# A change to a kernel

A Trainium2 kernel in Tile for eight cores. Each change is traced through the code before it is run; then its result is given, and at the end why.

## The inputs

From the reference program:

~~~python
kernel_name = 'mk_seq_postln_d1_jaxref_r4_fb3145'
~~~

The reference program's inputs, by name, type and shape, before any split over the cores:

~~~text
L0_attn_hidden_states: bfloat16 [8, 2048, 256]
L0_attn_in_proj_w: bfloat16 [1024, 256]
L0_attn_conv1d_w: bfloat16 [512, 4]
L0_attn_conv1d_b: bfloat16 [512]
L0_attn_x_proj_w: bfloat16 [48, 512]
L0_attn_dt_proj_w: bfloat16 [512, 16]
L0_attn_dt_proj_b: bfloat16 [512]
L0_attn_A_log: bfloat16 [512, 16]
L0_attn_D_param: bfloat16 [512]
L0_attn_out_proj_w: bfloat16 [256, 512]
L0_ffn_gate_w: bfloat16 [8, 256]
L0_ffn_ln_w: bfloat16 [256]
L0_ffn_ln_b: bfloat16 [256]
L0_ffn_fc1s: bfloat16 [8, 1024, 256]
L0_ffn_b1s: bfloat16 [8, 1024]
L0_ffn_fc2s: bfloat16 [8, 256, 1024]
L0_ffn_b2s: bfloat16 [8, 256]
~~~

## The kernel

This version passes the check below.

~~~python
from concourse import mybir
import concourse.bass as bass
from concourse.libnrt import PhysicalAddress, get_dma_mask_from_physical, logical_to_physical_core_id
from concourse.masks import make_identity
from concourse.kernels.custom_comms.mesh import tile_mesh_allgather_device, tile_mesh_alltoall_device
F32 = mybir.dt.float32
BF = mybir.dt.bfloat16
I32 = mybir.dt.int32
AF = mybir.ActivationFunctionType
OP = mybir.AluOpType
AX = mybir.AxisListType
ET = mybir.EngineType
PSUM = bass.MemoryType.PSUM
DRAM = bass.MemoryType.DRAM
L, DM, DI, NS = 2048, 256, 512, 16
T = 1024
NCH = T // 128
NE, FF, CAP = 8, 1024, 32
KTOP = 2048.0
EPS = 1e-5
NTH = 7
BASE, SIZE = (0, 12), (12, 4)
GROUPS = [list(range(8))]
def input_shard_spec():
    return {"L0_attn_hidden_states": (("core_a", "core_b", "hbm"), None, None)}
def kernel(tc, ins, outs):
    nc = tc.nc
    I = {k[3:]: v for k, v in ins.items()}
    hid = I["attn_hidden_states"][0]
    with tc.tile_pool(name="const", bufs=1) as cp, tc.tile_pool(name="dram", bufs=1, space=DRAM) as dp:
        ident = cp.tile([128, 128], BF, name="ident")
        make_identity(nc, ident[:])
        xr = cp.tile([128, 16, 264], F32, name="xr")
        yb = cp.tile([128, 16, 256], BF, name="yb")
        st = cp.tile([128, 16, 2], F32, name="st")
        qv = cp.tile([128, 16, 8], F32, name="qv")
        sc = cp.tile([128, 16, 8], F32, name="sc")
        gsb = cp.tile([128, 8], F32, name="gsb")
        ones = cp.tile([128, 128], BF, name="ones")
        nc.vector.memset(ones[:], 1.0)
        mhalf = cp.tile([128, NCH], F32, name="mhalf")
        nc.gpsimd.memset(mhalf[:], -0.5)
        def rsqrt(out, v):
            n = out.shape[1]
            nc.gpsimd.tensor_scalar(out, v, EPS, None, OP.add)
            nc.gpsimd.tensor_tensor(out, out, mhalf[:, 0:n].unsqueeze(2), OP.pow)
        iot = cp.tile([128, CAP, 8], BF, name="iot")
        nc.gpsimd.iota(iot[:], [[1, CAP], [0, 8]], base=0, channel_multiplier=0, allow_small_or_imprecise_dtypes=True)
        tri = cp.tile([128, 128], BF, name="tri")
        nc.gpsimd.affine_select(tri[:], ones[:], pattern=[[1, 128]], compare_op=OP.is_gt, fill=0.0, base=0, channel_multiplier=-1)
        onef = cp.tile([128, 128], F32, name="onef")
        nc.gpsimd.memset(onef[:], 1.0)
        jt, j78, kt, th0, dt8 = (cp.tile([128, NTH], F32, name=k) for k in ("jt", "j78", "kt", "th0", "dt8"))
        for j in range(NTH):
            nc.gpsimd.memset(jt[:, j:j + 1], j + 1.0)
            nc.gpsimd.memset(j78[:, j:j + 1], (j + 1.0) * 7.0 / 8.0)
            nc.gpsimd.memset(kt[:, j:j + 1], 16384.0 - (KTOP if j < 4 else 2 * KTOP))
            nc.gpsimd.memset(th0[:, j:j + 1], 8.0 ** -(j + 1))
            nc.gpsimd.memset(dt8[:, j:j + 1], 8.0 ** -(j + 1) - (8.0 ** -(j + 2) if j < NTH - 1 else 0.0))
        fc1d = dp.tile([8, 128, 2, 1024], BF, name="fc1d")
        fc2d = dp.tile([8, 128, 8, 256], BF, name="fc2d")
        def ln1(h):
            sl = slice(h * NCH, (h + 1) * NCH)
            m, v = st[:, sl, 0:1], st[:, sl, 1:2]
            q, w1, q2, nb, q22, nb2 = (qv[:, sl, i:i + 1] for i in range(6))
            V = nc.vector
            B3 = [128, NCH, 8]
            lt = sc[:, sl, :]
            V.tensor_tensor(lt, gsb[:].unsqueeze(1).broadcast_to(B3), m.broadcast_to(B3), OP.mult)
            V.tensor_tensor(lt, xr[:, sl, 256:264], lt, OP.subtract)
            V.tensor_tensor(lt, lt, q.broadcast_to(B3), OP.mult)
            V.tensor_reduce(w1, lt, AX.X, OP.max)
            V.tensor_tensor(lt, lt, w1.broadcast_to(B3), OP.subtract)
            nc.scalar.activation(lt, lt, AF.Exp)
            V.tensor_reduce(w1, lt, AX.X, OP.add)
            V.reciprocal(w1, w1)
            V.tensor_tensor(lt, lt, w1.broadcast_to(B3), OP.mult)
            yield
            V.tensor_tensor(w1, q, q, OP.mult)
            V.tensor_tensor(w1, w1, v, OP.mult)
            rsqrt(w1, w1)
            yield
            yield
            yield
            V.tensor_tensor(q2, q, w1, OP.mult)
            V.scalar_tensor_tensor(nb, m, -1.0, q2, OP.mult, OP.mult)
            V.tensor_scalar(q22, q, 2.0, None, OP.mult)
            V.scalar_tensor_tensor(nb2, m, -1.0, q22, OP.mult, OP.mult)
            yield
            for c in range(h * NCH, (h + 1) * NCH):
                nc.scalar.activation(yb[:, c, :], xr[:, c, 0:256], AF.Identity, bias=qv[:, c, 3:4], scale=qv[:, c, 2:3])
                nc.scalar.activation(xr[:, c, 0:256], xr[:, c, 0:256], AF.Identity, bias=qv[:, c, 5:6], scale=qv[:, c, 4:5])
                yield
        with tc.tile_pool(name="mw", bufs=1) as mw, \
             tc.tile_pool(name="mm", bufs=2) as mm, \
             tc.tile_pool(name="mps", bufs=2, space=PSUM) as ps, \
             tc.tile_pool(name="yps", bufs=1, space=PSUM) as yps:
            winT = mw.tile([128, 2, 1024], BF, name="winT")
            nc.sync.dma_start_transpose(out=winT[:, :, 0:512], in_=I["attn_in_proj_w"][0:512, :])
            hTs = []
            for h in range(2):
                hT = mm.tile([128, 2, T], BF, name="hT")
                hTs.append(hT)
            nc.sync.dma_start_transpose(out=hTs[0][:], in_=hid[0:T, :])
            nc.sync.dma_start_transpose(out=winT[:, :, 512:1024], in_=I["attn_in_proj_w"][512:1024, :])
            xpT = mw.tile([128, 4, 48], BF, name="xpT")
            nc.sync.dma_start_transpose(out=xpT[:], in_=I["attn_x_proj_w"][:, :])
            wo = mw.tile([128, 4, 272], BF, name="wo")
            nc.sync.dma_start_transpose(out=wo[:, :, 0:256], in_=I["attn_out_proj_w"][:, :])
            nc.sync.dma_start_transpose(out=hTs[1][:], in_=hid[T:2 * T, :])
            cwb = mw.tile([128, 4, 4], BF, name="cwb")
            nc.scalar.dma_start(out=cwb[:], in_=I["attn_conv1d_w"].rearrange("(t p) k -> p t k", p=128))
            vb = mw.tile([128, 3, 4], BF, name="vb")
            with nc.allow_non_contiguous_dma(reason="small vectors"):
                for i, k in enumerate(("attn_conv1d_b", "attn_dt_proj_b", "attn_D_param")):
                    nc.scalar.dma_start(out=vb[:, i, :], in_=I[k].rearrange("(t p) -> p t", p=128))
            dtwn = mw.tile([128, 4, 16], BF, name="dtwn")
            nc.scalar.dma_start(out=dtwn[:], in_=I["attn_dt_proj_w"].rearrange("(t p) k -> p t k", p=128))
            alb = mw.tile([128, 4, 16], BF, name="alb")
            nc.scalar.dma_start(out=alb[:], in_=I["attn_A_log"].rearrange("(t p) k -> p t k", p=128))
            gwn = mw.tile([8, 256], BF, name="gwn")
            nc.scalar.dma_start(out=gwn[:], in_=I["ffn_gate_w"][:, :])
            won = mm.tile([128, 2, 1024], BF, name="wst", bufs=1)[:, :, 0:512]
            nc.scalar.dma_start(out=won, in_=I["attn_out_proj_w"].rearrange("(k p) d -> p k d", p=128))
            cwf = mw.tile([128, 4, 4], F32, name="cwf")
            nc.vector.tensor_copy(cwf[:], cwb[:])
            dgw = mw.tile([128, 4, 4, 128], BF, name="dgw")
            for d in range(1, 4):
                for k in range(4):
                    nc.vector.tensor_scalar(dgw[:, d, k, :], ident[:], cwf[:, d, k:k + 1], None, OP.mult)
            vf = mw.tile([128, 3, 4], F32, name="vf")
            nc.vector.tensor_copy(vf[:], vb[:])
            negA = mw.tile([128, 4, 16], F32, name="negA")
            nc.scalar.activation(negA[:], alb[:], AF.Exp)
            nc.vector.tensor_scalar(negA[:], negA[:], -1.0, None, OP.mult)
            dgD = mw.tile([128, 4, 128], BF, name="dgD")
            dtwT = mw.tile([16, 512], BF, name="dtwT")
            gT = mw.tile([128, 2, 8], BF, name="gT")
            xcar = mw.tile([128, 4, 3], BF, name="xcar")
            hcar = mw.tile([128, 64], F32, name="hcar")
            crow = [dp.tile([16, T], BF, name=f"crow{h}") for h in range(2)]
            def warm_up():
                warm = ps.tile([128, 512], F32, name="warm", tag="misc")
                for i in range(40):
                    nc.tensor.matmul(warm[:, 0:128], ident[:], ident[:], start=True, stop=True)
            def setup_small():
                tp = ps.tile([128, 512], BF, name="tp", tag="misc")
                for d in range(4):
                    nc.tensor.transpose(tp[0:16, d * 128:(d + 1) * 128], dtwn[:, d, :], ident[:])
                nc.vector.tensor_copy(dtwT[:], tp[0:16, 0:512])
            def setup_gate():
                for k in range(4):
                    nc.gpsimd.tensor_scalar(dgw[:, 0, k, :], ident[:], cwf[:, 0, k:k + 1], None, OP.mult)
                for d in range(4):
                    nc.gpsimd.tensor_scalar(dgD[:, d, :], ident[:], vf[:, 2, d:d + 1], None, OP.mult)
                tp = ps.tile([128, 512], BF, name="tp", tag="misc")
                for k in range(2):
                    nc.tensor.transpose(tp[:, k * 8:(k + 1) * 8], gwn[:, k * 128:(k + 1) * 128], ident[0:8, 0:8])
                nc.vector.tensor_copy(gT[:], tp[:, 0:16].rearrange("p (k e) -> p k e", k=2))
                tg = ps.tile([128, 512], F32, name="tg", tag="misc")
                for d in range(4):
                    for k in range(2):
                        nc.tensor.matmul(tg[:, d * 8:(d + 1) * 8], won[:, k, d * 128:(d + 1) * 128], gT[:, k, :], start=(k == 0), stop=(k == 1))
                for k in range(2):
                    nc.tensor.matmul(tg[:, 32:40], ones[:], gT[:, k, :], start=(k == 0), stop=(k == 1))
                nc.vector.tensor_copy(wo[:, :, 256:264], tg[:, 0:32].rearrange("p (k e) -> p k e", k=4))
                nc.vector.tensor_copy(gsb[:], tg[:, 32:40])
            S = {}
            def proj(wide, fill, evac):
                if wide:
                    p = ps.tile([128, T], F32, name="bu")
                    for nb in range(2):
                        fill(p[:, nb * 512:(nb + 1) * 512], nb)
                    evac(p[:], slice(0, T))
                else:
                    for nb in range(2):
                        p = ps.tile([128, 512], F32, name="p", tag="misc")
                        fill(p[:], nb)
                        evac(p[:], slice(nb * 512, (nb + 1) * 512))
                        if nb == 0:
                            yield 0
            def prologue(h):
                hT = hTs[h]
                direct = h == 0
                A = nc.scalar
                xpre = mm.tile([128, 4, T + 4], BF, name="xpre", bufs=1)
                if h == 0:
                    nc.vector.memset(xpre[:, :, 0:3], 0.0)
                else:
                    A.copy(xpre[:, :, 0:3], xcar[:])
                for et in range(4):
                    def fill(p, nb):
                        for k in range(2):
                            nc.tensor.matmul(p, winT[:, k, et * 128:(et + 1) * 128], hT[:, k, nb * 512:(nb + 1) * 512], start=(k == 0), stop=(k == 1))
                    def evac(p, sl):
                        A.copy(xpre[:, et, 3 + sl.start:3 + sl.stop], p)
                    yield from proj(direct, fill, evac)
                    if not direct:
                        yield 0
                if h == 0:
                    nc.vector.tensor_copy(xcar[:], xpre[:, :, T:T + 3])
                us, szs, deltas, xdts, dgB = [], [], [], [], []
                def do_conv(d):
                    u = mm.tile([128, T], BF, name="u", bufs=7)
                    us.append(u)
                    def fill(p, nb):
                        for k in range(4):
                            nc.tensor.matmul(p, dgw[:, d, k, :], xpre[:, d, k + nb * 512:k + nb * 512 + 512], start=(k == 0), stop=(k == 3))
                    def evac(p, sl):
                        A.activation(u[:, sl], p, AF.Silu if direct else AF.Identity, bias=vf[:, 0, d:d + 1])
                    yield from proj(direct, fill, evac)
                def conv_by_taps(d):
                    u = mm.tile([128, T], BF, name="u", bufs=7)
                    us.append(u)
                    acc = mm.tile([128, T], F32, name="dA", bufs=4)
                    nc.vector.tensor_scalar(acc[:], xpre[:, d, 0:T], cwf[:, d, 0:1], vf[:, 0, d:d + 1], OP.mult, OP.add)
                    for k in range(1, 4):
                        nc.vector.scalar_tensor_tensor(acc[:], xpre[:, d, k:k + T], cwf[:, d, k:k + 1], acc[:], OP.mult, OP.add)
                    return u, acc
                def do_z(d):
                    sz = mm.tile([128, T], BF, name="sz", bufs=6)
                    szs.append(sz)
                    def fill(p, nb):
                        for k in range(2):
                            nc.tensor.matmul(p, winT[:, k, 512 + d * 128:512 + (d + 1) * 128], hT[:, k, nb * 512:(nb + 1) * 512], start=(k == 0), stop=(k == 1))
                    def evac(p, sl):
                        A.copy(sz[:, sl], p)
                    yield from proj(False, fill, evac)
                def silus(ts):
                    for t in ts:
                        A.activation(t[:], t[:], AF.Silu)
                if direct:
                    setup_small()
                    u, acc = conv_by_taps(0)
                    for d in range(1, 4):
                        yield from do_conv(d)
                        if d == 1:
                            A.activation(u[:], acc[:], AF.Silu)
                else:
                    for d in range(3):
                        yield from do_conv(d)
                        yield (0, 0, 42)[d]
                    silus(us[0:2])
                    yield 0
                    yield from do_conv(3)
                    yield 46
                    silus(us[2:4])
                    yield 47
                xd = mm.tile([48, T], BF, name="xd", bufs=1)
                def fill(p, nb):
                    for d in range(4):
                        nc.tensor.matmul(p[0:48, :], xpT[:, d, :], us[d][:, nb * 512:(nb + 1) * 512], start=(d == 0), stop=(d == 3))
                def evac(p, sl):
                    if h == 0:
                        for nb in range(2):
                            nc.vector.tensor_copy(xd[:, nb * 512:(nb + 1) * 512], p[0:48, nb * 512:(nb + 1) * 512])
                    else:
                        A.copy(xd[:, sl], p[0:48, :])
                yield from proj(direct, fill, evac)
                if not direct:
                    yield 0
                nc.sync.dma_start(out=crow[h][:], in_=xd[32:48, :])
                bt = mm.tile([128, NCH, 16, 2], BF, name="bt", bufs=2)
                p = ps.tile([128, 512], F32, name="p", tag="misc")
                for c in range(NCH):
                    for d in range(4):
                        nc.tensor.matmul(p[:, c * 16:(c + 1) * 16], us[d][:, c * 128:(c + 1) * 128], xpT[:, d, 16:32], start=(d == 0), stop=(d == 3))
                A.copy(bt[:], p[:, 0:NCH * 16].rearrange("p (c n) -> p c n", n=16).unsqueeze(3).broadcast_to([128, NCH, 16, 2]))
                if not direct:
                    yield 0
                def do_dt(d, now=False):
                    dl = mm.tile([128, T], F32, name="dl", bufs=6)
                    deltas.append(dl)
                    def fill(p, nb):
                        nc.tensor.matmul(p, dtwT[:, d * 128:(d + 1) * 128], xd[0:16, nb * 512:(nb + 1) * 512], start=True, stop=True)
                    def evac(p, sl):
                        A.activation(dl[:, sl], p, AF.Softplus if now else AF.Identity, bias=vf[:, 1, d:d + 1])
                    yield from proj(now, fill, evac)
                def first_xdt():
                    xdt = mm.tile([128, T], BF, name="xdt")
                    nc.vector.tensor_tensor(xdt[:], deltas[0][:], us[0][:], OP.mult)
                    xt = mm.tile([128, NCH, 128], BF, name="xt", bufs=6)
                    tp = ps.tile([128, NCH, 128], BF, name="tp", tag="misc")
                    for c in range(NCH):
                        nc.tensor.transpose(tp[:, c, :], xdt[:, c * 128:(c + 1) * 128], ident[:])
                    nc.vector.tensor_copy(xt[:], tp[:])
                    xdts.append(xt)
                part = {}
                def do_xdt(d, q):
                    if q == 0:
                        part[d] = mm.tile([128, T], BF, name="xdt")
                    sl = slice(q * T // 4, (q + 1) * T // 4)
                    nc.gpsimd.tensor_tensor(part[d][:, sl], deltas[d][:, sl], us[d][:, sl], OP.mult)
                    if q == 3:
                        xt = mm.tile([128, NCH, 128], BF, name="xt", bufs=6)
                        nc.sync.dma_start_transpose(out=xt[:], in_=part.pop(d)[:])
                        xdts.append(xt)
                def do_dgB(n):
                    t = mm.tile([128, NCH, 128], BF, name="dgB", bufs=17)
                    D4 = [128, NCH, 64, 2]
                    nc.vector.tensor_tensor(t[:].rearrange("p c (t i) -> p c t i", i=2), ident[:].rearrange("p (t i) -> p t i", i=2).unsqueeze(1).broadcast_to(D4), bt[:, :, n, :].unsqueeze(2).broadcast_to(D4), OP.mult)
                    dgB.append(t)
                S[h] = (us, szs, deltas, xdts, dgB, do_dgB, do_xdt)
                def plus(ds):
                    for d in ds:
                        A.activation(deltas[d][:], deltas[d][:], AF.Softplus)
                if direct:
                    yield from do_dt(0, True)
                    do_dgB(0)
                    first_xdt()
                    do_dgB(1)
                    yield 1
                    yield from do_dt(1)
                    yield 0
                    setup_gate()
                    yield 0
                    plus([1])
                    yield 6
                    yield from do_z(0)
                    yield 0
                    yield from do_z(1)
                    yield 11
                    silus(szs[0:2])
                    yield 13
                    yield from do_dt(2)
                    yield 0
                    yield from do_dt(3)
                    yield 17
                    plus([2, 3])
                    yield 20
                    yield from do_z(2)
                    yield 0
                    yield from do_z(3)
                    yield 25
                    silus(szs[2:4])
                else:
                    yield from do_dt(0)
                    yield 0
                    yield from do_dt(1)
                    yield 55
                    plus([0, 1])
                    yield 57
                    yield from do_z(0)
                    yield 0
                    yield from do_z(1)
                    yield 62
                    silus(szs[0:2])
                    yield 64
                    yield from do_dt(2)
                    yield 0
                    yield from do_dt(3)
                    yield 69
                    plus([2, 3])
                    yield 76
                    yield from do_z(2)
                    yield 0
                    yield from do_z(3)
                    yield 81
                    silus(szs[2:4])
            def outproj(h, ozs):
                hT = hTs[h]
                for c in range(NCH):
                    if h == 1 and c % 2 == 1:
                        p = ps.tile([128, T], F32, name="bu")
                    else:
                        p = ps.tile([128, 512], F32, name="p", tag="misc")
                    sl = slice(c * 128, (c + 1) * 128)
                    for k in range(2):
                        nc.tensor.matmul(p[:, k * 128:(k + 1) * 128], hT[:, k, sl], ident[:], start=(k == 0), stop=False)
                    for k in range(2):
                        nc.tensor.matmul(p[:, 256:264], hT[:, k, sl], gT[:, k, :], start=False, stop=False)
                    for d in range(4):
                        nc.tensor.matmul(p[:, 0:264], ozs[d][:, sl], wo[:, d, 0:264], start=False, stop=(d == 3))
                    cg = h * NCH + c
                    nc.scalar.copy(xr[:, cg, :], p[:, 0:264])
                    b6 = mm.tile([128, 6], F32, name="b6")
                    nc.vector.bn_stats(b6[:], p[:, 0:256])
                    nc.vector.bn_aggr(st[:, cg, :], b6[:])
                    if h == 0 and c % 4 == 3:
                        rsqrt(qv[:, cg - 3:cg + 1, 0:1], st[:, cg - 3:cg + 1, 1:2])
                    elif h == 1 and c % 2 == 1:
                        rsqrt(qv[:, cg - 1:cg + 1, 0:1], st[:, cg - 1:cg + 1, 1:2])
                    yield
                yield
                yield
            def stage_weights():
                for e in range(8):
                    s1 = mm.tile([128, 2, 1024], BF, name="wst", bufs=1)
                    nc.sync.dma_start_transpose(out=s1[:], in_=I["ffn_fc1s"][e])
                    yield
                    nc.sync.dma_start(out=fc1d[e], in_=s1[:])
                    yield
                    s2 = mm.tile([128, 8, 256], BF, name="wst", bufs=1)
                    nc.sync.dma_start_transpose(out=s2[:], in_=I["ffn_fc2s"][e])
                    yield
                    nc.sync.dma_start(out=fc2d[e], in_=s2[:])
                    yield
            OZ = [[], []]
            live = {}
            def feed(i):
                h, d, n = i // 64, i // 16 % 4, i % 16
                us, szs, deltas, xdts, dgB, do_dgB, _ = S[h]
                cb = mm.tile([128, T], BF, name="cb", bufs=3)
                nc.sync.dma_start(out=cb[:], in_=crow[h][n:n + 1, :].partition_broadcast(128))
                dA = mm.tile([128, T], F32, name="dA", bufs=4)
                nc.scalar.activation(dA[:], deltas[d][:], AF.Exp, scale=negA[:, d, n:n + 1])
                live[i] = [cb, dA]
            def fill(i):
                h, d, n = i // 64, i // 16 % 4, i % 16
                xdts, dgB = S[h][3], S[h][4]
                bu = ps.tile([128, T], F32, name="bu")
                for c in range(NCH):
                    nc.tensor.matmul(bu[:, c * 128:(c + 1) * 128], xdts[d][:, c, :], dgB[n][:, c, :], start=True, stop=True)
                live[i].append(bu)
            def scan(i):
                h, j = i // 64, i % 64
                cb, dA, bu = live[i]
                hh = mm.tile([128, T], BF, name="hh", bufs=3)
                nc.vector.tensor_tensor_scan(hh[:], dA[:], bu[:], 0.0 if h == 0 else hcar[:, j:j + 1], OP.mult, OP.add)
                if h == 0:
                    nc.gpsimd.tensor_copy(hcar[:, j:j + 1], hh[:, T - 1:T])
                gg = mm.tile([128, T], BF, name="gg", bufs=3)
                (nc.vector if i == 127 else nc.gpsimd).tensor_tensor(gg[:], hh[:], cb[:], OP.mult)
                live[i] = gg
            def gather_y(i):
                h, d, n = i // 64, i // 16 % 4, i % 16
                us, szs = S[h][0], S[h][1]
                if n == 0:
                    live["y"] = yps.tile([128, T], F32, name="y")
                y, gg = live["y"], live.pop(i)
                for nb in range(2):
                    nc.tensor.matmul(y[:, nb * 512:(nb + 1) * 512], ident[:], gg[:, nb * 512:(nb + 1) * 512], start=(n == 0), stop=(n == 15))
                if n == 10:
                    for nb in range(2):
                        nc.tensor.matmul(y[:, nb * 512:(nb + 1) * 512], dgD[:, d, :], us[d][:, nb * 512:(nb + 1) * 512], start=False, stop=False)
                if n == 15:
                    oz = mm.tile([128, T], BF, name="oz", bufs=4)
                    for sl in ([slice(0, 512), slice(512, T)] if i == 127 else [slice(0, T)]):
                        nc.vector.tensor_tensor(oz[:, sl], szs[d][:, sl], y[:, sl], OP.mult)
                    OZ[h].append(oz)
            def step(g):
                if g is not None:
                    next(g, None)
            def tail0():
                yield from outproj(0, OZ[0])
                yield from ln1(0)
            XDT = {(0, 1): 5, (0, 2): 19, (0, 3): 27, (1, 0): 56, (1, 1): 62, (1, 2): 72, (1, 3): 82}
            with tc.manual_schedule(engines={ET.Activation, ET.PE, ET.DVE, ET.Pool, ET.SP}):
                pro0, pro1, wts, t0 = prologue(0), prologue(1), stage_weights(), tail0()
                warm_up()
                hold0 = next(pro0)
                feed(0)
                feed(1)
                fill(0)
                hold = 27
                for i in range(130):
                    if i + 2 < 16:
                        S[0][5](i + 2)
                    if 51 <= i < 67:
                        S[1][5](i - 51)
                    if i + 2 < 128:
                        feed(i + 2)
                    if i + 1 < 128:
                        fill(i + 1)
                    if i < 128:
                        scan(i)
                    if i >= 2:
                        gather_y(i - 2)
                    for (xh, xd), i0 in XDT.items():
                        if i0 <= i < i0 + 4:
                            S[xh][6](xd, i - i0)
                    if hold0 <= i:
                        hold0 = next(pro0, 999)
                    if hold <= i:
                        hold = next(pro1, 999)
                    if i >= 70:
                        step(t0)
                    if i % 4 == 3:
                        step(wts)
                for _ in t0:
                    pass
                for _ in wts:
                    pass
                for _ in outproj(1, OZ[1]):
                    pass
        with tc.tile_pool(name="ew", bufs=1) as ew, \
             tc.tile_pool(name="em", bufs=2) as em, \
             tc.tile_pool(name="eps", bufs=1, space=PSUM) as ps:
            fc1 = [ew.tile([128, 2, 1024], BF, name=f"fc1_{e}") for e in range(8)]
            fc2 = [ew.tile([128, 8, 256], BF, name=f"fc2_{e}") for e in range(8)]
            loads = [(t[e], dr[e]) for e in range(8) for t, dr in ((fc1, fc1d), (fc2, fc2d))]
            for t, dr in loads[:2]:
                nc.sync.dma_start(out=t[:], in_=dr)
            l1 = ln1(1)
            next(l1)
            se = ew.tile([128, 8, 16], F32, name="se")
            nc.vector.tensor_copy(se[:], sc[:].rearrange("p c e -> p e c"))
            al = ew.tile([128, 8, 16], F32, name="al")
            tile_mesh_alltoall_device(tc, al[:], se[:], replica_groups=GROUPS)
            og = [ew.tile([128, 8, 1024], BF, name=f"og{i}") for i in range(2)]
            lwb = ew.tile([128, 2, 2], BF, name="lwb")
            with nc.allow_non_contiguous_dma(reason="small vectors"):
                nc.sync.dma_start(out=lwb[:, 0, :], in_=I["ffn_ln_w"].rearrange("(t p) -> p t", p=128))
                nc.sync.dma_start(out=lwb[:, 1, :], in_=I["ffn_ln_b"].rearrange("(t p) -> p t", p=128))
            lw = ew.tile([128, 2, 2], F32, name="lw")
            nc.gpsimd.tensor_copy(lw[:], lwb[:])
            b1n = ew.tile([64, 128], BF, name="b1n")
            nc.sync.dma_start(out=b1n[:], in_=I["ffn_b1s"].rearrange("e (k p) -> (e k) p", p=128))
            b1 = ew.tile([128, 64], F32, name="b1")
            tpb = ps.tile([128, 512], BF, name="tpb", tag="pz", bufs=3)
            nc.tensor.transpose(tpb[:, 0:64], b1n[:], ident[0:64, 0:64])
            nc.scalar.copy(b1[:], tpb[:, 0:64])
            b2 = ew.tile([128, 8, 256], BF, name="b2")
            scb = ew.tile([128, 16, 8], BF, name="scb")
            nc.gpsimd.tensor_copy(scb[:], sc[:])
            mark = dp.tile([2, 16], F32, name="mark")
            hold_loads = tc.manual_schedule(engines={ET.SP})
            hold_loads.__enter__()
            nc.sync.dma_start(out=mark[0:1, :], in_=al[0:1, 0, :])
            nc.sync.dma_start(out=b2[:], in_=I["ffn_b2s"].rearrange("e d -> (e d)").unsqueeze(0).partition_broadcast(128))
            for t, dr in loads[2:13]:
                nc.sync.dma_start(out=t[:], in_=dr)
            alf = al[:].rearrange("p r c -> p (r c)")
            lo = ew.tile([128, 1], F32, name="lo")
            wd = ew.tile([128, 1], F32, name="wd")
            gs = ew.tile([128, 1], F32, name="gs")
            base = ew.tile([128, NTH], F32, name="base")
            jks = [ew.tile([128, 128], BF, name=f"jk{j}") for j in range(NTH + 1)]
            ge = ew.tile([128, NTH], F32, name="ge")
            th = th0
            act_order = tc.manual_schedule(engines={ET.Activation})
            act_order.__enter__()
            for it in range(8):
                cn = em.tile([128, NTH], F32, name="cn")
                for j in range(4, NTH):
                    nc.scalar.activation(jks[j][:], alf, AF.Sign, bias=th[:, j:j + 1], scale=-1.0, accum_out=cn[:, j:j + 1])
                for j in range(4):
                    nc.vector.tensor_scalar(jks[j][:], alf, th[:, j:j + 1], 0.0, OP.is_lt, OP.add, accum_out=cn[:, j:j + 1])
                if it == 1:
                    nc.vector.tensor_scalar(wd[:], lo[:], 7.0 / 8.0, None, OP.mult)
                elif it > 1:
                    nc.vector.scalar_tensor_tensor(lo[:], gs[:], wd[:, 0:1], lo[:], OP.mult, OP.add)
                    nc.vector.tensor_scalar(wd[:], wd[:], 1.0 / 8.0, None, OP.mult)
                if 1 <= it < 7:
                    nc.vector.tensor_scalar(gs[:], wd[:], 1.0 / 8.0, None, OP.mult)
                    nc.vector.tensor_scalar(base[:], jt[:], gs[:, 0:1], lo[:, 0:1], OP.mult, OP.add)
                pc = ps.tile([128, NTH], F32, name="pc", tag="py", bufs=2)
                nc.tensor.matmul(pc[:], onef[:], cn[:], start=True, stop=True)
                if it == 0:
                    nc.vector.scalar_tensor_tensor(ge[:], pc[:], 1.0, kt[:], OP.mult, OP.is_le)
                    nc.vector.scalar_tensor_tensor(jks[NTH][:, 0:NTH], ge[:], 1.0, dt8[:], OP.mult, OP.mult, accum_out=lo[:])
                    th = em.tile([128, NTH], F32, name="th")
                    nc.vector.tensor_scalar(th[:], j78[:], lo[:, 0:1], lo[:, 0:1], OP.mult, OP.add)
                else:
                    nc.vector.scalar_tensor_tensor(ge[:], pc[:], 1.0, kt[:], OP.mult, OP.is_le, accum_out=gs[:])
                    if it < 7:
                        th = em.tile([128, NTH], F32, name="th")
                        nc.vector.scalar_tensor_tensor(th[:], wd[:].broadcast_to([128, NTH]), gs[:, 0:1], base[:], OP.mult, OP.add)
                    else:
                        nc.vector.scalar_tensor_tensor(lo[:], gs[:], wd[:, 0:1], lo[:], OP.mult, OP.add)
                if it == 0:
                    for _ in range(4):
                        next(l1)
                else:
                    next(l1, None)
            tha = ew.tile([128, 8, 1], F32, name="tha")
            tile_mesh_allgather_device(tc, tha[:], lo[:], "R p f -> S p R f", replica_groups=GROUPS)
            for _ in l1:
                pass
            act_order.__exit__(None, None, None)
            hold_loads.__exit__(None, None, None)
            mk = ew.tile([128, 16, 8], BF, name="mk")
            nc.vector.tensor_tensor(mk[:], sc[:], tha[:].rearrange("p e o -> p o e").broadcast_to([128, 16, 8]), OP.is_ge)
            pp = ps.tile([128, 256], F32, name="pp", tag="pz", bufs=3)
            mkf = mk[:].rearrange("p c e -> p (c e)")
            nc.tensor.matmul(pp[:, 0:128], tri[:], mkf, start=True, stop=True)
            nc.tensor.matmul(pp[:, 128:256], ones[:], mkf, start=True, stop=True)
            mxc = ew.tile([128, 1], F32, name="mxc")
            nc.vector.tensor_reduce(mxc[:], pp[:, 128:256], AX.X, OP.max)
            mxi = ew.tile([128, 1], I32, name="mxi")
            nc.vector.tensor_copy(mxi[:], mxc[:])
            warm = ps.tile([128, 512], F32, name="warm", tag="pf", bufs=3)
            for i in range(14):
                nc.tensor.matmul(warm[:, 0:128], ident[:], mkf, start=True, stop=True)
            pos = ew.tile([128, 16, 8], F32, name="pos")
            nc.vector.tensor_scalar(pos[:], mk[:], -1000.0, 1000.0, OP.mult, OP.add)
            nc.vector.tensor_tensor(pos[:], pos[:], pp[:, 0:128].rearrange("p (c e) -> p c e", e=8), OP.add)
            gl = ew.tile([128, 1], F32, name="gl")
            rz = ew.tile([128, 1], F32, name="rz")
            nc.gpsimd.tensor_copy(rz[:], mxc[:])
            s2 = ew.tile([128, 16, 2], F32, name="s2")
            rs = ew.tile([128, 16, 2], F32, name="rs")
            ohw = ew.tile([128, 2, 16, CAP, 8], BF, name="ohw")
            oh, wh = ohw[:, 0], ohw[:, 1]
            og = [t[:] for t in og] + [ohw[:].rearrange("p a c j e -> p (a c j e)").rearrange("p (r f) -> p r f", r=8)]
            def tables(out, slot):
                S4 = [128, 4, CAP, 8]
                pb = em.tile([128, 4, 8], BF, name="pb")
                nc.vector.tensor_copy(pb[:], slot)
                nc.vector.tensor_tensor(out, pb[:].unsqueeze(2).broadcast_to(S4), iot[:].unsqueeze(1).broadcast_to(S4), OP.is_equal)
            def weigh(out, hot, score):
                S4 = [128, 4, CAP, 8]
                nc.vector.tensor_tensor(out, hot, score.unsqueeze(2).broadcast_to(S4), OP.mult)
            def gather(rows, hot, xt, act, c2s):
                for c2 in c2s:
                    for k in range(2):
                        p = ps.tile([128, 2, CAP, 8], F32, name="pg", tag="pf" if act and k == 1 else "pz", bufs=3)
                        for cc in range(2):
                            c = c2 * 2 + cc
                            nc.tensor.matmul(p[:, cc].rearrange("p j e -> p (j e)"), rows[:, c, k * 128:(k + 1) * 128], hot[:, c].rearrange("p j e -> p (j e)"), start=True, stop=True)
                        o = xt[:, k, :, c2 * 2:c2 * 2 + 2, :].rearrange("p e c j -> p c j e")
                        if act and k == 1:
                            nc.scalar.activation(o, p[:], AF.Identity, bias=lw[:, 1, k:k + 1], scale=lw[:, 0, k:k + 1])
                        else:
                            nc.vector.tensor_scalar(o, p[:], lw[:, 0, k:k + 1], lw[:, 1, k:k + 1], OP.mult, OP.add)
            def flip(hot, wT):
                p = ps.tile([128, 8, 128], BF, name="pw", tag="pz", bufs=3)
                for e in range(8):
                    nc.tensor.transpose(p[:, e, :], hot[:, :, :, e].rearrange("p c j -> p (c j)"), ident[:])
                nc.vector.tensor_copy(wT, p[:])
            def up(e, xt, hx, f0, nf):
                n = hx.shape[2]
                p = ps.tile([128, 512], F32, name="pf", tag="pf", bufs=3)
                for f in range(f0, f0 + nf):
                    for k in range(2):
                        nc.tensor.matmul(p[:, (f - f0) * n:(f - f0 + 1) * n], fc1[e][:, k, f * 128:(f + 1) * 128], xt[:, k, e].rearrange("p c j -> p (c j)"), start=(k == 0), stop=(k == 1))
                for f in range(f0, f0 + nf):
                    nc.scalar.activation(hx[:, f, :], p[:, (f - f0) * n:(f - f0 + 1) * n], AF.Gelu_apprx_tanh, bias=b1[:, e * 8 + f:e * 8 + f + 1])
            def down(e, hx, ys):
                for s in range(ys.shape[1]):
                    p = ps.tile([128, 512], F32, name="py", tag="py", bufs=2)
                    for f in range(8):
                        nc.tensor.matmul(p[:, 0:256], hx[:, f, s * 128:(s + 1) * 128], fc2[e][:, f, :], start=(f == 0), stop=(f == 7))
                        if f % 4 == 3:
                            yield
                    nc.vector.tensor_tensor(ys[:, s, e, :], p[:, 0:256], b2[:, e, :], OP.add)
            def combine(c0, wT, ys, pair):
                pz = [ps.tile([128, 512], F32, name="pz", tag="pz", bufs=3) for _ in range(2)]
                for e in range(8):
                    for cc in (pair, pair + 1):
                        r = slice(cc * 32, (cc + 1) * 32)
                        nc.tensor.matmul(pz[cc - pair][:, 0:256], wT[r, e, :], ys[r, e, :], start=(e == 0), stop=(e == 7), tile_position=(cc * 32, 0))
                for cc in (pair, pair + 1):
                    row = xr[:, bass.ds(c0 + cc, 1), 0:256]
                    nc.vector.tensor_tensor(row, row, pz[cc - pair][:, 0:256].unsqueeze(1), OP.add)
            xts = [ew.tile([128, 2, 8, SIZE[g], CAP], BF, name=f"xt{g}") for g in range(2)]
            wTs = [ew.tile([128, SIZE[g] // 4, 8, 128], BF, name=f"wT{g}") for g in range(2)]
            yss = [ew.tile([128, SIZE[g] // 4, 8, 256], BF, name=f"ys{g}") for g in range(2)]
            def experts():
                with tc.manual_schedule(engines={ET.PE, ET.Activation, ET.DVE}):
                    nc.scalar.activation(gl[:], rz[:], AF.Gelu_apprx_tanh)
                    for c0 in (0, 4, 8):
                        tables(oh[:, c0:c0 + 4], pos[:, c0:c0 + 4, :])
                    gather(yb[:, 0:12], oh[:, 0:12], xts[0], True, range(6))
                    tables(oh[:, 12:16], pos[:, 12:16, :])
                    for c0 in (0, 4, 8, 12):
                        weigh(wh[:, c0:c0 + 4], oh[:, c0:c0 + 4], scb[:, c0:c0 + 4])
                    for t in og[0:2]:
                        tf = t.bitcast(F32).rearrange("p r f -> p (r f)")
                        nc.gpsimd.tensor_scalar(tf, rz[:].broadcast_to([128, 4096]), 0.0, None, OP.mult)
                    hxs = {}
                    for u in range(17):
                        dn = None
                        if u > 0:
                            pg, pe = divmod(u - 1, 8)
                            dn = down(pe, hxs[u - 1], yss[pg])
                        if u < 16:
                            g, e = divmod(u, 8)
                            hxs[u] = em.tile([128, 8, SIZE[g] * CAP], BF, name="hx")
                            nf = (1, 4)[g]
                            for f in range(0, 8, nf):
                                up(e, xts[g], hxs[u], f, nf)
                                if dn is not None:
                                    next(dn, None)
                        if dn is not None:
                            for _ in dn:
                                pass
                        if 1 <= u <= 2:
                            gather(yb[:, 12:16], oh[:, 12:16], xts[1], False, [u - 1])
                        elif 4 <= u <= 6:
                            flip(wh[:, (u - 4) * 4:(u - 3) * 4], wTs[0][:, u - 4])
                        elif u == 7:
                            flip(wh[:, 12:16], wTs[1][:, 0])
                        elif 8 <= u <= 14:
                            if u == 8:
                                ctx = slots(6)
                                cc = ctx.__enter__()
                            i = u - 8
                            if i < 6:
                                combine(i // 2 * 4, wTs[0][:, i // 2], yss[0][:, i // 2], i % 2 * 2)
                            if i > 0:
                                j = i - 1
                                finish(j * 2, og[j // 2][:, :, j % 2 * 512:(j % 2 + 1) * 512], cc, cc.sems[j], True)
                            if i < 6:
                                moments(i * 2)
                            else:
                                ctx.__exit__(None, None, None)
                                ctx = slots(2)
                                cc = ctx.__enter__()
                    for i in range(2):
                        combine(12, wTs[1][:, 0], yss[1][:, 0], i * 2)
                        moments(12 + i * 2)
                        finish(12 + i * 2, og[0][:, :, i * 512:(i + 1) * 512], cc, cc.sems[i], False)
                    ctx.__exit__(None, None, None)
            def spill(c0):
                rows, hot, whot = (yss[0][:, i].rearrange("p e d -> p (e d)")[:, 0:1024] for i in range(3))
                rows = rows.rearrange("p (c d) -> p c d", d=256)
                hot, whot = (t.rearrange("p (c j e) -> p c j e", c=4, j=CAP) for t in (hot, whot))
                nc.vector.tensor_copy(rows, yb[:, bass.ds(c0, 4), :])
                tables(hot, pos2[:, bass.ds(c0, 4), :])
                weigh(whot, hot, scb[:, bass.ds(c0, 4), :])
                gather(rows, hot, xts[1], False, range(2))
                flip(whot, wTs[1][:, 0])
                for e in range(8):
                    hx = em.tile([128, 8, 4 * CAP], BF, name="hx")
                    for f in (0, 4):
                        up(e, xts[1], hx, f, 4)
                    for _ in down(e, hx, yss[1]):
                        pass
                for pair in (0, 2):
                    combine(c0, wTs[1][:, 0], yss[1][:, 0], pair)
            def to_first(cc, recv, dst, src):
                for arm in tc.SwitchCoreId([ET.Pool], n=128):
                    r = arm.logical % 8
                    first = logical_to_physical_core_id(arm.logical - r)
                    pa = PhysicalAddress.from_phys(first)
                    cc.remote_dma(dst[:, r, :], src, remote_sem=recv, pid=pa.pnc, routing_id=pa.rid,
                                  dma_engine_mask=get_dma_mask_from_physical(arm.pa.phys, first))
                    if r == 0:
                        n = sum(bin(get_dma_mask_from_physical(logical_to_physical_core_id(arm.logical + q), first)).count("1") for q in range(8))
                        cc.wait_inc(recv, n, acquire=[dst])
            def slots(k):
                return tc.collective(replica_groups=GROUPS, shared_outs=og if k == 6 else og[0:1], sems=k, stream="out", alternate_barrier_sems=True)
            def moments(c0):
                for c in (c0, c0 + 1):
                    b6 = em.tile([128, 6], F32, name="b6")
                    nc.vector.bn_stats(b6[:], xr[:, c, 0:256])
                    nc.vector.bn_aggr(s2[:, c, :], b6[:])
                rsqrt(rs[:, c0:c0 + 2, 0:1], s2[:, c0:c0 + 2, 1:2])
            def finish(c0, dst, cc, recv, early):
                r2, n2 = rs[:, c0:c0 + 2, 0:1], rs[:, c0:c0 + 2, 1:2]
                nc.vector.scalar_tensor_tensor(n2, s2[:, c0:c0 + 2, 0:1], -1.0, r2, OP.mult, OP.mult)
                ob = em.tile([128, 2, 256], BF, name="ob", bufs=3)
                nc.vector.tensor_scalar(ob[:, 0, :], xr[:, c0, 0:256], r2[:, 0], n2[:, 0], OP.mult, OP.add)
                if early:
                    nc.gpsimd.tensor_scalar(ob[:, 1, :], xr[:, c0 + 1, 0:256], r2[:, 1], n2[:, 1], OP.mult, OP.add)
                else:
                    nc.scalar.activation(ob[:, 1, :], xr[:, c0 + 1, 0:256], AF.Identity, bias=n2[:, 1], scale=r2[:, 1])
                to_first(cc, recv, dst, ob[:].rearrange("p c d -> p (c d)"))
                for r in range(8):
                    nc.sync.dma_start(out=outs[0][r, c0 * 128:(c0 + 2) * 128, :].rearrange("(c p) d -> p c d", p=128), in_=dst[:, r, :].rearrange("p (c d) -> p c d", d=256))
            pos2 = ew.tile([128, 16, 8], F32, name="pos2")
            tc.mark_branch_hint_location("spill", "LikelyTaken")
            over = nc.values_load(mxi[0:1, 0:1], min_val=0, max_val=128)
            with tc.If(over > CAP, label="spill"):
                for t, dr in loads[13:]:
                    nc.sync.dma_start(out=t[:], in_=dr)
                nc.vector.tensor_copy(pos2[:], pos[:])
                with tc.For_i(0, 128 // CAP - 1):
                    nc.vector.tensor_scalar(pos2[:], pos2[:], -float(CAP), None, OP.add)
                    with tc.For_i(0, 16, 4) as c0:
                        spill(c0)
            for t, dr in loads[13:]:
                nc.sync.dma_start(out=t[:], in_=dr)
            experts()
~~~

## The check

Each version is built for the chip and then run in the instruction-level simulator with its race detector on. The run must end, and the outputs must be finite and agree with the reference within bounds. A version can fail by a data race, a semaphore race, a deadlock, NaN or inf, wrong values, a read of memory that it has not written, or a refusal by the build. The simulator fills memory that was never written with NaN and refuses most reads of bytes that still belong to an earlier tile. Tile gives a tile its slot at its first write; tiles of one tag take their slots in the order in which the code first writes them, while other ready work may be reordered; a deadlock over slots is found when the kernel is built.

## Change 1, to the kernel above

~~~diff
--- before.py
+++ after.py
@@ -349,40 +349,57 @@
                     yield from do_dt(2)
                     yield 0
                     yield from do_dt(3)
-                    yield 69
+                    yield 78
                     plus([2, 3])
-                    yield 76
+                    yield 82
                     yield from do_z(2)
                     yield 0
                     yield from do_z(3)
-                    yield 81
+                    yield 88
                     silus(szs[2:4])
-            def outproj(h, ozs):
+            def outproj(h, c, ozs, p):
                 hT = hTs[h]
+                sl = slice(c * 128, (c + 1) * 128)
+                for k in range(2):
+                    nc.tensor.matmul(p[:, k * 128:(k + 1) * 128], hT[:, k, sl], ident[:], start=(k == 0), stop=False)
+                for k in range(2):
+                    nc.tensor.matmul(p[:, 256:264], hT[:, k, sl], gT[:, k, :], start=False, stop=False)
+                for d in range(4):
+                    nc.tensor.matmul(p[:, 0:264], ozs[d][:, sl], wo[:, d, 0:264], start=False, stop=(d == 3))
+            def outproj0():
+                junk = mm.tile([128, 256], BF, name="junk", bufs=1)
                 for c in range(NCH):
-                    if h == 1 and c % 2 == 1:
+                    p = ps.tile([128, 512], F32, name="p", tag="misc")
+                    outproj(0, c, OZ[0], p)
+                    nc.scalar.activation(xr[:, c, 0:256], p[:, 0:256], AF.Identity, accum_out=st[:, c, 0:1])
+                    nc.scalar.copy(xr[:, c, 256:264], p[:, 256:264])
+                    yield
+                yield
+                sl = slice(0, NCH)
+                nc.vector.tensor_scalar(qv[:, sl, 6:7], st[:, sl, 0:1], -1.0 / 256, None, OP.mult)
+                nc.vector.tensor_scalar(st[:, sl, 0:1], st[:, sl, 0:1], 1.0 / 256, None, OP.mult)
+                for c in range(NCH):
+                    nc.scalar.activation(junk[:], xr[:, c, 0:256], AF.Square, bias=qv[:, c, 6:7], accum_out=st[:, c, 1:2])
+                    yield
+                yield
+                nc.vector.tensor_scalar(st[:, sl, 1:2], st[:, sl, 1:2], 1.0 / 256, None, OP.mult)
+                rsqrt(qv[:, sl, 0:1], st[:, sl, 1:2])
+                yield
+                yield
+            def outproj1():
+                for c in range(NCH):
+                    if c % 2 == 1:
                         p = ps.tile([128, T], F32, name="bu")
                     else:
                         p = ps.tile([128, 512], F32, name="p", tag="misc")
-                    sl = slice(c * 128, (c + 1) * 128)
-                    for k in range(2):
-                        nc.tensor.matmul(p[:, k * 128:(k + 1) * 128], hT[:, k, sl], ident[:], start=(k == 0), stop=False)
-                    for k in range(2):
-                        nc.tensor.matmul(p[:, 256:264], hT[:, k, sl], gT[:, k, :], start=False, stop=False)
-                    for d in range(4):
-                        nc.tensor.matmul(p[:, 0:264], ozs[d][:, sl], wo[:, d, 0:264], start=False, stop=(d == 3))
-                    cg = h * NCH + c
+                    outproj(1, c, OZ[1], p)
+                    cg = NCH + c
                     nc.scalar.copy(xr[:, cg, :], p[:, 0:264])
                     b6 = mm.tile([128, 6], F32, name="b6")
                     nc.vector.bn_stats(b6[:], p[:, 0:256])
                     nc.vector.bn_aggr(st[:, cg, :], b6[:])
-                    if h == 0 and c % 4 == 3:
-                        rsqrt(qv[:, cg - 3:cg + 1, 0:1], st[:, cg - 3:cg + 1, 1:2])
-                    elif h == 1 and c % 2 == 1:
+                    if c % 2 == 1:
                         rsqrt(qv[:, cg - 1:cg + 1, 0:1], st[:, cg - 1:cg + 1, 1:2])
-                    yield
-                yield
-                yield
             def stage_weights():
                 for e in range(8):
                     s1 = mm.tile([128, 2, 1024], BF, name="wst", bufs=1)
@@ -442,9 +459,9 @@
                 if g is not None:
                     next(g, None)
             def tail0():
-                yield from outproj(0, OZ[0])
+                yield from outproj0()
                 yield from ln1(0)
-            XDT = {(0, 1): 5, (0, 2): 19, (0, 3): 27, (1, 0): 56, (1, 1): 62, (1, 2): 72, (1, 3): 82}
+            XDT = {(0, 1): 5, (0, 2): 19, (0, 3): 27, (1, 0): 56, (1, 1): 62, (1, 2): 82, (1, 3): 90}
             with tc.manual_schedule(engines={ET.Activation, ET.PE, ET.DVE, ET.Pool, ET.SP}):
                 pro0, pro1, wts, t0 = prologue(0), prologue(1), stage_weights(), tail0()
                 warm_up()
@@ -473,7 +490,7 @@
                         hold0 = next(pro0, 999)
                     if hold <= i:
                         hold = next(pro1, 999)
-                    if i >= 70:
+                    if i >= 68:
                         step(t0)
                     if i % 4 == 3:
                         step(wts)
@@ -481,8 +498,7 @@
                     pass
                 for _ in wts:
                     pass
-                for _ in outproj(1, OZ[1]):
-                    pass
+                outproj1()
         with tc.tile_pool(name="ew", bufs=1) as ew, \
              tc.tile_pool(name="em", bufs=2) as em, \
              tc.tile_pool(name="eps", bufs=1, space=PSUM) as ps:
~~~

### Trace

1. The diff, in order.
 - `prologue(1)`: resume points 69, 76 and 81 become 78, 82 and 88. These place `plus([2, 3])`, `do_z(2)`/`do_z(3)` and `silus(szs[2:4])`. Tags touched: "misc", "sz", "dl".
 - `outproj` becomes a plain function holding only the matmuls into a given `p`.
 - `outproj0` is new. It adds tile `junk` (512 B per partition, tag "junk"), ACT sums into `st[:, c, 0:1]`, ACT squares into `st[:, c, 1:2]`, and DVE scaling into `qv[:, sl, 6:7]` and `st`. One `rsqrt` covers 8 columns.
 - `outproj1` keeps the old `bn_stats` path for h=1 and is no longer a generator.
 - `tail0` uses `outproj0`. XDT (1,2) moves from 72 to 82 and (1,3) from 82 to 90. `step(t0)` starts at 68, and the last call becomes `outproj1()`.

2. When does `pro1` actually resume? From `hold = 27`, the four projections take i=27..34. Conv 0, 1 and 2 take 35..40, and `silus` runs at 42. Conv 3 runs at 43 and 44, `silus` at 46, and `xd` at 47 and 48. `crow`/`bt` come at 49, dt 0 and 1 at 50..53, `plus([0, 1])` at 55, z at 57..60, and `silus` at 62. `do_dt(2)` then runs at 64 and 65, `do_dt(3)` at 66 and 67, ending with `yield 78`. New: `plus([2, 3])` at 78, `do_z(2)` at 82 and 83, `do_z(3)` at 84 and 85, `silus(szs[2:4])` at 88.

3. Does `do_xdt` read `deltas` before Softplus? XDT (1,2) runs at 82..85 and (1,3) at 90..93, both after i=78. The in-place activation precedes the Pool product in the code, so Tile records the dependency. With the old slot 72, (1,2) would have preceded 78, but it moved too. Closed by `(1, 2): 82`.

4. Are the consumers later? Index 96 (h=1, d=2, n=0) is fed at i=94 and filled at i=95. `xdts[2]` is appended at q=3, i=85. Index 112 is fed at i=110 and filled at 111; `xdts[3]` is appended at 93. List order stays 0, 1, 2, 3. `szs[2]` is first read by `gather_y(111)` at i=113, after `silus` at 88. All closed.

5. Slots. "sz" has 6: h=1 tile 2 takes h=0's first slot at i=82, last read at `gather_y(15)`, i=17. "xt" has 6: (1,2) takes h=0's first, last read by `fill(15)`. "xdt" has 2, with one partial tile at a time. "oz" has 4: OZ[1]'s first is written by `gather_y(79)` at i=81 and needs every read of `OZ[0][0]`, which are the `outproj0` matmuls. Those run at i=68..75, so they stand earlier in PE order. No write waits on later code.

6. Is `OZ[0]` full at i=68? Its last entry comes from `gather_y(63)` at i=65, so `ozs[3]` exists. Closed by `if i >= 68`.

7. `outproj0` by hand.
 - i=68..75: c=0..7, each with a "misc" tile, matmuls and two ACT reads.
 - i=76: the bare `yield`.
 - i=77: the two DVE scalings and Square c=0. Squares run through c=7 at i=84.
 - i=85: `yield`.
 - i=86: variance scaling and `rsqrt`. i=87: `yield`.
 - i=88: `ln1(0)` starts. i=89: its `rsqrt`. i=92: `q2`, `nb`. i=93..100: the eight row pairs.
 All of it ends before i=129, and `for _ in t0` drains any rest.

8. PSUM. "bu" is 2 x 2 banks, "misc" 2 and `y` 2, so 8 in all, unchanged. In `outproj` only the first matmul has `start=True`. The Trainium skill's PSUM page says that this clears the bits of the whole bank and that later writes without the flag overwrite where bits are clear. Columns 128:256 and 256:264 therefore begin clean, then accumulate. `p` is read by ACT twice, after the last matmul. `pro1` uses "misc" at 64..67 and 82..85, and each tile is evacuated before the next request.

9. Does `accum_out` add onto unwritten `st`? The threshold loop gives `accum_out=cn[:, j:j + 1]` a fresh `cn` with no memset, which under a NaN-filled memory only works if the sum replaces the destination. The Trainium skill's activation-table page says the accumulator adds the fp32 results along the free dim. A bf16 `junk` therefore does not round the sum, and the destination `st` is F32.

10. Arithmetic. `qv6 = -sum/256` is computed before `st0` is scaled in place, so it sees the raw sum. Square with `bias=qv[:, c, 6:7]` gives (x-mean)^2; the sum over 256 columns is scaled by 1/256, the population variance that `bn_aggr` gave. `qv` has 8 columns and `ln1` binds 0..5, so column 6 is free. `junk` is only written. Columns 256:264 of `xr` are written by the separate `nc.scalar.copy`. `ln1(0)` reads mean, variance, `q` and both parts of `xr`; all are written.

11. Operand legality. The DVE ops take [128,8,1] SBUF F32 views with immediates. `rsqrt` has n=8, and `mhalf` is `[128, NCH]`, so `mhalf[:, 0:8]` fits. The Pool ops touch SBUF only. ACT reads PSUM and writes SBUF.

12. Cross-engine order under `manual_schedule`. Each new wait points backwards: DVE at 77 waits ACT at 75, ACT Square waits DVE at 77, Pool at 86 waits DVE. The SP transpose at 85 waits Pool's last product at 85; Pool's `gg(85)` before it needs `cb` 85, issued on SP at 83. No cycle. Stage-weight transposes fall at 83, 87, 91, 95, on the same SP stream.

13. Space, in bytes per partition. Const: 28256. `mw`: 14336. `mm` before: hT 8192, wst 4096, xpre 8224, u 14336, dA 16384, sz 12288, xd 2048, bt 1024, dl 24576, xdt 4096, xt 12288, dgB 34816, cb, hh and gg 18432, oz 8192, b6 64; sum 169056. With `junk`, 169568. Total 212160, against 208 KiB = 212992 by the skill's SBUF page. It leaves 832 bytes, tight, and the page writes "≈208", so a small reserve is the remaining risk.

14. `outproj1`: `cg = NCH + c`, alternating "misc" and "bu" as before, `b6` from the same tag, `rsqrt` at odd c over two columns. The removed `yield`s only paced a drained generator. `ln1(1)` finds `st` and `qv[..0]` for columns 8..15 written.

15. Weighing. No fault was found. The riskiest new access is the Pool read of `deltas[2]` at i=82, closed by `plus([2, 3])` at 78. The statistics are the same quantities in fp32, so routing should not shift beyond rounding. The residual doubt is the 832-byte margin. The forecast is a pass.

Verdict before the run: it passes the check (chance of passing: 88 in 100).

### Result

The version passed the check.

## Why change 1 passed

A near version deadlocked:

~~~text
concourse.bass_interp.DeadlockException: Deadlock detected!
Tile oz_2500 (needed by I-2501, InstTensorTensor from kernel.py::457) is waiting for a slot of tag 'oz' (without tag= or offset=, a tile's tag is its name) of pool 'mm' (bufs=4); all of that tag's slots are held by oz_1289, oz_1697, oz_2143, oz_896.
Tile y_2521 (needed by I-2522, InstMatmult from kernel.py::450) is waiting for a slot of tag 'y' (without tag= or offset=, a tile's tag is its name) of pool 'yps' (bufs=1); all of that tag's slots are held by y_2170.
[cut]
~~~

From that version to this one (the hunks that bear on the fault; 2 others are left out):

~~~diff
--- before.py
+++ after.py
@@ -369,22 +369,21 @@
             def outproj0():
                 junk = mm.tile([128, 256], BF, name="junk", bufs=1)
-                for c0 in (0, 4):
-                    sl = slice(c0, c0 + 4)
-                    for c in range(c0, c0 + 4):
-                        p = ps.tile([128, 512], F32, name="p", tag="misc")
-                        outproj(0, c, OZ[0], p)
-                        nc.scalar.activation(xr[:, c, 0:256], p[:, 0:256], AF.Identity, accum_out=st[:, c, 0:1])
-                        nc.scalar.copy(xr[:, c, 256:264], p[:, 256:264])
-                        yield
+                for c in range(NCH):
+                    p = ps.tile([128, 512], F32, name="p", tag="misc")
+                    outproj(0, c, OZ[0], p)
+                    nc.scalar.activation(xr[:, c, 0:256], p[:, 0:256], AF.Identity, accum_out=st[:, c, 0:1])
+                    nc.scalar.copy(xr[:, c, 256:264], p[:, 256:264])
                     yield
-                    nc.vector.tensor_scalar(qv[:, sl, 6:7], st[:, sl, 0:1], -1.0 / 256, None, OP.mult)
-                    nc.vector.tensor_scalar(st[:, sl, 0:1], st[:, sl, 0:1], 1.0 / 256, None, OP.mult)
-                    for c in range(c0, c0 + 4):
-                        nc.scalar.activation(junk[:], xr[:, c, 0:256], AF.Square, bias=qv[:, c, 6:7], accum_out=st[:, c, 1:2])
-                        yield
+                yield
+                sl = slice(0, NCH)
+                nc.vector.tensor_scalar(qv[:, sl, 6:7], st[:, sl, 0:1], -1.0 / 256, None, OP.mult)
+                nc.vector.tensor_scalar(st[:, sl, 0:1], st[:, sl, 0:1], 1.0 / 256, None, OP.mult)
+                for c in range(NCH):
+                    nc.scalar.activation(junk[:], xr[:, c, 0:256], AF.Square, bias=qv[:, c, 6:7], accum_out=st[:, c, 1:2])
                     yield
-                    nc.vector.tensor_scalar(st[:, sl, 1:2], st[:, sl, 1:2], 1.0 / 256, None, OP.mult)
-                    rsqrt(qv[:, sl, 0:1], st[:, sl, 1:2])
-                    yield
+                yield
+                nc.vector.tensor_scalar(st[:, sl, 1:2], st[:, sl, 1:2], 1.0 / 256, None, OP.mult)
+                rsqrt(qv[:, sl, 0:1], st[:, sl, 1:2])
+                yield
                 yield
             def outproj1():
@@ -492,5 +491,5 @@
                     if hold <= i:
                         hold = next(pro1, 999)
-                    if i >= 84:
+                    if i >= 68:
                         step(t0)
                     if i % 4 == 3:
~~~

The narrow place is tag `oz`, with four slots. `outproj0` reads all four `OZ[0]` tiles for every `c`, so none is released before the matmuls of `c` = 7. The fifth `oz` is written on DVE by `gather_y(79)` in trip 81. In trip 82 `gather_y(80)` asks for a new `y`, whose single slot is freed only by that DVE write. The order is manual, so a PE matmul that waits for `y` holds back every later one.

`if i >= 68:` puts the eight columns in trips 68 to 75, ahead of both requests. The near version began at 84 and broke the columns 4 + 4 around the statistics, which puts `c` = 7 in trip 98. The message shows two waits of the circle: `oz_2500` waits on four held slots, and `y_2521`, needed by an `InstMatmult`, waits on `y_2170`. That `y_2170` is the accumulator of `gather_y(64)` to `gather_y(79)` follows from the code and is likely. The kernel before the change was protected by `if i >= 70:`, with columns in trips 70 to 77.

The rule comes from the code's manual order and slot counts, confirmed by the message: a slot's last reader must precede, on its engine, any instruction waiting on that slot's next writer.

On a chip. No chip run of this version is shown, and a pass in the simulator leaves that open.

The trace in hindsight. The forecast was right, and step 5 decided it: OZ[1]'s first tile comes at i=81 and its slot is free after trips 68..75. It left out the `y` half of the circle, and step 15 named `deltas[2]` as the riskiest access instead.

Step 12 is false in "Stage-weight transposes fall at 83, 87, 91, 95": `step(wts)` alternates a transpose with a store, so 83 and 91 are transposes and 87 and 95 are stores. The finding of no cycle stands.

The pass settles the two doubts left open: the space total in step 13 fits, and `accum_out` into unwritten `st` in step 9 yields no NaN in the simulator.

To carry over. When a manually ordered kernel moves or splits the last readers of a tag whose slots are all held, find the trip of the final reader and compare it with the trip where the next tile of that tag is written and where the same engine first waits on that write.
